# A change to a kernel

A Trainium2 kernel in raw Bass. Each change is traced through the code before it is run; then its result is given, and at the end why.

## The inputs

From the reference program:

~~~python
kernel_name = 'mk_adj_preln_d4_adj_r2_cad9c5'
~~~

The reference program's inputs, by name, type and shape:

~~~text
x: float32 [16, 512, 128]
adj: float32 [512, 512]
L0_gnn_W1: float32 [128, 128]
L0_gnn_b1: float32 [128]
L0_gnn_W2: float32 [128, 128]
L0_gnn_b2: float32 [128]
L1_gnn_Wg0: float32 [128, 128]
L1_gnn_bg0: float32 [128]
L1_gnn_Wg1: float32 [128, 128]
L1_gnn_bg1: float32 [128]
L1_gnn_Wih: float32 [4, 512, 128]
L1_gnn_Whh: float32 [4, 512, 128]
L1_gnn_bih: float32 [4, 512]
L1_gnn_bhh: float32 [4, 512]
L2_gnn_W1: float32 [256, 128]
L2_gnn_b1: float32 [256]
L2_gnn_g1: float32 [256]
L2_gnn_be1: float32 [256]
L2_gnn_W2: float32 [128, 256]
L2_gnn_b2: float32 [128]
L2_gnn_g2: float32 [128]
L2_gnn_be2: float32 [128]
L3_gnn_Wqkv: float32 [128, 384]
L3_gnn_Wo: float32 [128, 128]
~~~

## The kernel

This version passes the check below. Parts that the changes do not touch are left out, as marked.

~~~python
from contextlib import ExitStack, contextmanager
import concourse.bass as bass
from concourse import mybir
F32=mybir.dt.float32
ALU=mybir.AluOpType
ACT=mybir.ActivationFunctionType
AX=mybir.AxisListType
P=128
N=512
NT=N//P
class Steps:
    def __init__(self, sem, base=0):
        self.sem, self.base, self.n = sem, base, 0
    def inc(self, ins):
        self.n += 1
        ins.then_inc(self.sem, 1)
    def at(self):
        return self.base + self.n
def column(ap3, i):
    return ap3[:, :, bass.ds(i, 1)].rearrange("p t o -> p (t o)")
def constants(nc, sem, ident, ones, below, sub):
    filled=sem("filled"); shaped=sem("shaped")
    with nc.Block() as block:
        @block.gpsimd
        def _(pool):
# ... lines 26 to 29 left out
            nc.gpsimd.affine_select(out=below[:],in_=below[:],compare_op=ALU.is_gt,fill=0.0,base=-1,pattern=[[P,NT],[-1,N]],channel_multiplier=1).then_inc(shaped,1)
            nc.gpsimd.affine_select(out=sub[:],in_=sub[:],compare_op=ALU.is_equal,fill=0.0,base=-1,pattern=[[P,NT],[-1,N]],channel_multiplier=1).then_inc(shaped,1)
            pool.wait_ge(shaped,3)
def laplacian(nc, sem, psum, ident, adj_dram, adj, adjT, deg, L):
    with ExitStack() as c:
        sb1=lambda n,s: c.enter_context(nc.sbuf_tensor(n,s,F32))
# ... lines 36 to 38 left out
        with nc.Block() as block:
# ... lines 40 to 55 left out
            def _(act):
                for t in range(NT):
                    act.wait_ge(tr,t+1)
                    nc.scalar.copy(adjT[:,t,:],psum[t][:]).then_inc(copied,1)
                act.wait_ge(step,5+NT)
                nc.scalar.activation(st[:,4,:],st[:,3,:],ACT.Sqrt).then_inc(rt,1)
            @block.vector
            def _(v):
                k=Steps(step)
                def link(ins):
                    k.inc(ins); v.wait_ge(step,k.at())
                v.wait_ge(loaded,16)
                nc.vector.tensor_reduce(st[:,0,:],adj[:],AX.X,ALU.add).then_inc(step,1); k.n+=1
# ... lines 69 to 86 left out
                assert k.n==DIS
# ... lines 88 to 93 left out
                        k.inc(nc.vector.scalar_tensor_tensor(out=b[:,t,t*P:(t+1)*P],in0=ident[:],scalar=st[:,3,t:t+1],in1=b[:,t,t*P:(t+1)*P],op0=ALU.mult,op1=ALU.add))
                v.wait_ge(bc,1)
                link(nc.vector.tensor_copy(row[:],psum[4][:]))
                for t in range(NT):
                    k.inc(nc.vector.scalar_tensor_tensor(out=L[:,t,:],in0=tmp[:,t,:],scalar=st[:,7,t:t+1],in1=row[:],op0=ALU.mult,op1=ALU.mult))
                    k.inc(nc.vector.tensor_tensor(LT[:,t,:],tmp2[:,t,:],row[:],ALU.mult))
                v.wait_ge(step,k.at())
                for t in range(NT):
                    link(nc.vector.scalar_tensor_tensor(out=L[:,t,:],in0=LT[:,t,:],scalar=st[:,7,t:t+1],in1=L[:,t,:],op0=ALU.mult,op1=ALU.add))
                for t in range(NT):
                    link(nc.vector.tensor_scalar(L[:,t,:],L[:,t,:],0.5,None,ALU.mult))
# ... lines 105 to 291 stand in the diff
        blk=sb1("diag_blk",[P,NT,P]); dc=sb1("d_col",[P,NT]); ab=sb1("abs_de",[P,2,N]); mx=sb1("max_de",[P,2]); ki=c.enter_context(nc.sbuf_tensor("k_int",[P,NT],mybir.dt.int32))
        step=sem("diag_step"); bc=sem("diag_bc"); io=sem("diag_iota")
        with nc.Block() as block:
            @block.gpsimd
            def _(pool):
                nc.gpsimd.iota(ki[:],[[P,NT]],base=0,channel_multiplier=1).then_inc(io,1)
            @block.tensor
            def _(pe):
                pe.wait_ge(step,NT+1)
                for t in range(NT):
                    ins=nc.tensor.matmul(psum[0][:,t*P:(t+1)*P],dc[:,t:t+1].broadcast_to([P,P]),ident[:],start=True,stop=True)
                ins.then_inc(bc,1)
            @block.vector
            def _(v):
                k=Steps(step)
                def link(ins):
                    k.inc(ins); v.wait_ge(step,k.at())
                for t in range(NT):
                    k.inc(nc.vector.tensor_tensor(blk[:,t,:],A_cols[:,t,t*P:(t+1)*P],ident[:],ALU.mult))
                v.wait_ge(step,k.at())
                link(nc.vector.tensor_reduce(dc[:],blk[:],AX.X,ALU.add))
                v.wait_ge(io,1)
                k.inc(nc.vector.tensor_copy(k_index[:],ki[:]))
                k.inc(nc.vector.memset(e[:,0:1],0.0))
                k.inc(nc.vector.memset(e[:,N:N+1],0.0))
                link(nc.vector.tensor_scalar(e[:,1:N],esub[:,0:N-1],-1.0,None,ALU.mult))
                v.wait_ge(bc,1)
                link(nc.vector.tensor_copy(d[:],psum[0][:]))
                k.inc(nc.vector.tensor_scalar(neg_d[:],d[:],-1.0,None,ALU.mult))
                link(nc.vector.scalar_tensor_tensor(out=neg_e2[:],in0=e[:],scalar=-1.0,in1=e[:],op0=ALU.mult,op1=ALU.mult))
                k.inc(nc.vector.tensor_scalar(neg_e2[:],neg_e2[:],-E2_MIN,None,ALU.min))
                k.inc(nc.vector.scalar_tensor_tensor(out=ab[:,0,:],in0=d[:],scalar=-1.0,in1=d[:],op0=ALU.mult,op1=ALU.max))
                link(nc.vector.scalar_tensor_tensor(out=ab[:,1,:],in0=e[:,0:N],scalar=-1.0,in1=e[:,0:N],op0=ALU.mult,op1=ALU.max))
                link(nc.vector.tensor_reduce(mx[:],ab[:],AX.X,ALU.max))
                link(nc.vector.scalar_tensor_tensor(out=bound[:],in0=mx[:,1:2],scalar=2.0,in1=mx[:,0:1],op0=ALU.mult,op1=ALU.add))
                link(nc.vector.tensor_scalar(bound[:],bound[:],1.001,1e-20,ALU.mult,ALU.add))
# ... lines 328 to 330 left out
UNROLL=16
LEVELS=5
LANES=1+LEVELS
LEAF=N>>LEVELS
PIVOT=1e-30
E2_MIN=1e-36
def eigenvalues(nc, sem, psum, ident, neg_d, neg_e2, bound, k_index, lam):
    with ExitStack() as c:
        sb1=lambda n,s: c.enter_context(nc.sbuf_tensor(n,s,F32))
# ... lines 340 to 343 left out
        step=sem("sturm_step"); points=sem("points_ready"); xd_ready=sem("x_less_d_ready"); swp=sem("sturm_row"); io=sem("grid_iota"); ready=sem("pivots_ready"); counted=sem("pivots_counted"); flagged=sem("pivots_flagged"); gcount=sem("grid_counted"); gps=sem("grid_ps")
# ... lines 345 to 348 left out
        with nc.Block() as block:
# ... lines 350 to 376 left out
            def _(act):
                def sweep(s):
                    for h in range(HALVES):
                        act.wait_ge(ready,s*HALVES+(h+1))
                        if h>=2: act.wait_ge(counted,s*HALVES+(h-1))
                        nc.scalar.activation(flag[:,h%2],ring[:,h%2].rearrange("p a u k -> p (a u k)"),ACT.Sign,bias=pivot[:,0:1]).then_inc(flagged,1)
# ... lines 383 to 385 left out
            def _(v):
                k=Steps(step)
                def link(ins):
                    k.inc(ins); v.wait_ge(step,k.at())
                def counts(s):
# ... lines 391 to 394 left out
                    for h in range(HALVES):
                        v.wait_ge(xd_ready,s*HALVES+(h+1))
                        for u in range(UNROLL):
                            for op in range(2):
                                for dr in range(2):
                                    a=h*UNROLL+u
                                    slot=u if dr==0 else UNROLL-1-u
                                    if at[dr]: v.wait_ge(swp,at[dr])
                                    R,S=rr[:,dr],ring[:,h%2,dr,slot,:]
# ... lines 404 to 457 left out
def eigenvectors(nc, sem, psum, ident, d, e, lam, Z, Zt):
    with ExitStack() as c:
        sb1=lambda n,s: c.enter_context(nc.sbuf_tensor(n,s,F32))
        LW=LANES*NT
# ... lines 462 to 469 left out
        DEEP=4
        LD=[[psum[2*i+dr][:,0:LEAF*LW] for dr in range(2)] for i in range(DEEP)]
        with nc.Block() as block:
# ... lines 473 to 483 left out
            def _(v):
                k=Steps(step)
                def link(ins):
                    k.inc(ins); v.wait_ge(step,k.at())
# ... lines 488 to 497 left out
                for l in range(1,LANES):
                    h=N>>l; n=(1<<l)-1; m=h//LEAF
                    k.inc(nc.vector.memset(ek[:,h:N:h,l],0.0))
                    cut=ea[:,h:N:h].unsqueeze(2).broadcast_to([P,n,NT])
# ... lines 502 to 540 left out
def vectors_from_factors(nc, sem, psum, ident, d, e, lam, fac, ek, Z, Zt):
    with ExitStack() as c:
        sb1=lambda n,s: c.enter_context(nc.sbuf_tensor(n,s,F32))
# ... lines 544 to 546 left out
        step=sem("vec2_step"); io=sem("vec2_iota"); bc=sem("lam_bc"); sq=sem("norm2_ready"); rt=sem("norm_root"); zt_ready=sem("zt_ready"); zp=sem("z_ps")
        sc=lambda j: s4[:,j,:]
        MN,MXP,NRM,Y,R,INV,ZL,RHO,VU,VAL,ACTV,REM,SGN,T0,T1=range(15)
        with nc.Block() as block:
# ... lines 551 to 572 left out
            def _(v):
                k=Steps(step)
                def link(ins):
                    k.inc(ins); v.wait_ge(step,k.at())
# ... lines 577 to 624 left out
                for l in range(1,LANES):
                    h=N>>l; nb=N//(2*h)
                    sweep(l)
                    C,V_,I=cz[:,:,0:nb],cv[:,:,0:nb],ind[:,:,0:nb]
                    below=lambda b: b[:,:,h-1:N:2*h]
# ... lines 630 to 659 left out
def back_transform(nc, sem, psum, ident, V, tau, U, UT):
    with ExitStack() as c:
        sb1=lambda n,s: c.enter_context(nc.sbuf_tensor(n,s,F32))
# ... lines 663 to 665 left out
        with nc.Block() as block:
# ... lines 667 to 716 left out
            def _(v):
                n=Steps(ps); k=Steps(dv)
                loc=sem("bt_local"); ll=Steps(loc)
                def link(ins):
                    k.inc(ins); v.wait_ge(dv,k.at())
                v.wait_ge(mk,2)
                v.wait_ge(ps,3*NT)
# ... lines 724 to 730 left out
                v.wait_ge(ps,3*NT+1)
                link(nc.vector.tensor_copy(MT[0][:].rearrange("p b c -> p (b c)"),psum[6][:]))
                link(nc.vector.tensor_tensor(TT[0][:],MT[0][:],ident[:].unsqueeze(1).broadcast_to([P,NT,P]),ALU.add))
                for q in range(1,7):
                    o=(q-1)%2
                    v.wait_ge(ps,3*NT+1+2*(q-1)+1)
                    link(nc.vector.tensor_copy(M[1-o][:].rearrange("p b c -> p (b c)"),psum[0][:]))
                    link(nc.vector.tensor_copy(MT[1-o][:].rearrange("p b c -> p (b c)"),psum[1][:]))
                    v.wait_ge(ps,3*NT+1+2*q)
# ... lines 740 to 743 left out
                for x,b in enumerate(reversed(range(NT))):
                    v.wait_ge(ps,p0+3*x+1)
                    link(nc.vector.tensor_copy(W[:],psum[3][:]))
                    v.wait_ge(ps,p0+3*x+2)
                    link(nc.vector.tensor_copy(W2[:],psum[7][:]))
                    v.wait_ge(ps,p0+3*x+3)
                    for t in range(b,NT):
                        ins=nc.vector.tensor_tensor(U[:,t,:],U[:,t,:],psum[t if t<3 else 4][:],ALU.subtract)
                        if t<NT-1: ll.inc(ins); v.wait_ge(loc,ll.at())
                    link(ins)
                for t in range(NT):
                    v.wait_ge(ps,p0+3*NT+t+1)
                    link(nc.vector.tensor_copy(UT[:,t,:],psum[5 if t==3 else t][:]))
def symmetric_eigenvectors(nc, sem, psum, ident, ones, adj_dram, adj, adjT, deg, U, UT):
    with ExitStack() as c:
        def scope():
            stack=c.enter_context(ExitStack())
            return stack, lambda name,shape: stack.enter_context(nc.sbuf_tensor(name,shape,F32))
        _,sb=scope()
        A=UT; V=sb("V",[P,NT,N]); tau=sb("tau",[P,N]); d=sb("d",[P,N]); e=sb("e",[P,N+1]); lam=sb("lam",[P,NT])
        subdiagonal,sb=scope()
        esub=sb("esub",[P,N])
        masks,sb=scope()
# ... lines 767 to 777 stand in the diff
        back_transform(nc,sem,psum,ident,V,tau,U,UT)
B=16
D=128
GROUP=4
EPS=1e-5
MAX_SKIP=4
def batch(ap4, b):
    return ap4[:, :, bass.ds(b, 1), :].rearrange("p t o d -> p t (o d)")
def load_parameters(nc, sem, psum, ident, prm, w):
    with ExitStack() as c:
        sb1=lambda n,s: c.enter_context(nc.sbuf_tensor(n,s,F32))
        rows=sb1("param_rows",[NROWS,P]); lw=[sb1("wih_in",[P,16,P]),sb1("whh_in",[P,16,P])]; w1=sb1("l2w1_in",[P,2,P]); w2=sb1("l2w2_in",[P,2*P])
        ld=sem("param_loaded"); tp=sem("param_ps"); ev=sem("param_done")
        with nc.Block() as block:
            @block.sync
            def _(sp):
                n=0
                def get(dst,src):
                    sp.dma_start(dst,src).then_inc(ld,16)
                for t in range(NT):
                    get(w["X"][:,t],prm["x"][:,t*P:(t+1)*P,:].rearrange("b p d -> p b d"))
                for name,(r,k) in ROWS.items():
                    src=prm[name]
                    src=src.rearrange("a (g j) -> (a g) j",j=P) if len(src.shape)==2 else src.rearrange("(g j) -> g j",j=P)
# ... lines 802 to 826 left out
            def _(v):
                for q in range(8):
                    v.wait_ge(tp,q+1)
                    dst=(w["WihT"],w["WhhT"])[q//4][:,(q%4)*4:(q%4)*4+4,:].rearrange("p g k -> p (g k)")
                    nc.vector.tensor_scalar(dst,psum[q][:],(1.0,0.5)[q//4],None,ALU.mult).then_inc(ev,1)
                v.wait_ge(tp,9)
                nc.vector.tensor_copy(w["cols"][:],psum[0][:,0:NROWS]).then_inc(ev,1)
# ... lines 834 to 837 left out
                nc.vector.tensor_tensor(w["gate_bias"][:,0],w["cols"][:,0:16],w["cols"][:,16:32],ALU.add).then_inc(ev,1)
# ... lines 839 to 841 left out
ROWS={"L1_gnn_bih":(0,16),"L1_gnn_bhh":(16,16),"L0_gnn_b1":(32,1),"L2_gnn_b1":(33,2),"L2_gnn_g1":(35,2),"L2_gnn_be1":(37,2),"L2_gnn_b2":(39,1),"L2_gnn_g2":(40,1),"L2_gnn_be2":(41,1),"L1_gnn_bg0":(42,1)}
NROWS=43
NLOADS=NT+len(ROWS)+4+6+2
def layernorm_relu(nc, sem, tag, X, H):
    with ExitStack() as c:
        sb1=lambda n,s: c.enter_context(nc.sbuf_tensor(n+tag,s,F32))
        bs=sb1("ln_bn",[P,NT,B,6]); st=sb1("ln_stats",[P,8,NT,B])
        stats=sem("ln_stats"+tag); step=sem("ln_step"+tag); vr=sem("ln_var"+tag); rt=sem("ln_root"+tag); co=sem("ln_coef"+tag); ou=sem("ln_out"+tag); last=sem("ln_last"+tag)
        MEAN,DIF,VAR,Y,Q,RS,NB=range(7)
        ACT_T=NT-1
        with nc.Block() as block:
# ... lines 853 to 855 left out
                def link(ins):
                    k.inc(ins); v.wait_ge(step,k.at())
# ... lines 858 to 891 left out
            def _(act):
                def root(t):
# ... lines 894 to 906 left out
def two_layers(nc, sem, tag, psum, H, M1, W1, b1, bias1, W2, b2row, M2, X=None, HT=None):
    with ExitStack() as c:
        sb1=lambda n,s: c.enter_context(nc.sbuf_tensor(n+tag,s,F32))
# ... lines 910 to 913 left out
        AGG,HID,OUT,Y=psum[0:2],psum[2:4],psum[4:6],psum[6:8]
# ... lines 915 to 1002 left out
def lstm_pass(nc, sem, psum, p, HT, WihT, WhhT, gate_bias):
# ... lines 1004 to 1006 left out
    cols=512 if whole else 2*per_batch
# ... lines 1008 to 1017 left out
    with ExitStack() as c:
        sb1=lambda n,s: c.enter_context(nc.sbuf_tensor(n+tag,s,F32))
        gt=sb1("gates",[P,2,4,cols]); C=sb1("cell2",[P,2,cols]); th=sb1("tanh_c",[P,2,cols]); h2=sb1("state2",[P,2,cols]); fa=sb1("forget",[P,2,cols]); ia=sb1("input",[P,2,cols])
        gates_ps=sem("gates_ps"+tag); gates_sb=sem("gates_sb"+tag); cell=sem("cell"+tag); tc=sem("tanh_c"+tag); st=sem("state"+tag); outd=sem("window_out"+tag); loc=sem("lstm_step"+tag)
        I,F_,G,O=range(4)
# ... lines 1023 to 1099 left out
def add_transposed(nc, sem, tag, psum, ident, HT, X, scale=None, bias=None):
    with ExitStack() as c:
        sb1=lambda n,s: c.enter_context(nc.sbuf_tensor(n+tag,s,F32))
# ... lines 1103 to 1131 left out
        sb1=lambda n,s: c.enter_context(nc.sbuf_tensor(n,s,F32))
        st=sb1("gm_stats",[P,6,NT]); row=sb1("gm_row",[P,N]); rs=sb1("gm_rowsum",[P,NT])
        step=sem("gm_step"); rt=sem("gm_root"); ps=sem("gm_ps"); dg=sem("gm_deg")
# ... lines 1135 to 1151 left out
                def link(ins):
                    k.inc(ins); v.wait_ge(step,k.at())
# ... lines 1154 to 1172 left out
def batchnorm_layers(nc, sem, psum, ident, H, HQ, AhT, W1T, W2T, cols, X):
    with ExitStack() as c:
        sb1=lambda n,s: c.enter_context(nc.sbuf_tensor(n,s,F32))
        Pm=sb1("pre1",[P,2,B,N]); st1=sb1("bn_stats1",[P,2,B,6]); st2=sb1("bn_stats2",[P,B,6]); ag=sb1("bn_aggr",[P,3,2]); co=sb1("bn_coef",[P,8,3]); scl=sb1("bn_scale",[P,3]); bia=sb1("bn_bias",[P,3])
        def coefficients(tag, lo, hi, stats):
# ... lines 1178 to 1180 left out
            VAR,Y,R,Z,RS=(co[:,i,lo:hi] for i in range(5))
# ... lines 1182 to 1189 left out
                    def link(ins):
                        k.inc(ins); v.wait_ge(step,k.at())
# ... lines 1192 to 1277 left out
        sb1=lambda n,s: c.enter_context(nc.sbuf_tensor(n,s,F32))
# ... lines 1279 to 1407 left out
def semaphores(nc):
    made=[]
    def sem(name):
        made.append(nc.alloc_semaphore(name=name)); return made[-1]
# ... lines 1412 to 1418 left out
        psum=[c.enter_context(nc.psum_tensor(f"ps{i}",[P,512],F32)) for i in range(8)]
        ident=sb("ident",[P,P]); ones=sb("ones",[P,P]); deg=sb("deg",[P,NT])
# ... lines 1421 to 1423 left out
        w={"X":sb("x",[P,NT,B,D]),"WihT":sb("WihT",[P,16,P]),"WhhT":sb("WhhT",[P,16,P]),"cols":sb("param_cols",[P,NROWS]),"L2W1T":sb("L2W1T",[P,2*P]),"L2W2T":sb("L2W2T",[P,2*P]),"gate_bias":sb("gate_bias",[P,2,16]),
           "L0_gnn_b2":sb("l0b2_row",[P,D]),"L1_gnn_bg1":sb("bg1_row",[P,D])}
        for n in ("L0_gnn_W1","L0_gnn_W2","L1_gnn_Wg0","L1_gnn_Wg1","L3_gnn_Wo"): w[n]=sb(n,[P,P])
        w["L3_gnn_Wqkv"]=sb("Wqkv",[P,3*P])
        parts=ExitStack(); sem=parts.enter_context(semaphores(nc))
        load_parameters(nc,sem,psum,ident,args,w)
        X=w["X"]; H=sb("h",[P,NT,B,D]); cols=w["cols"]
# ... lines 1431 to 1463 left out
~~~

## The check

Each version is built for the chip and then run in the instruction-level simulator with its race detector on. The run must end, and the outputs must be finite and agree with the reference within bounds. A version can fail by a data race, a semaphore race, a deadlock, NaN or inf, wrong values, a read of memory that it has not written, or a refusal by the build. The simulator fills memory that was never written with NaN and refuses most reads of bytes that still belong to an earlier tile. The race detector takes semaphore waits and drains, with what follows from them, as order. Queue order serves between TensorE's matmuls and transposes, except in the row-tile case below; on another engine it does not order a compute instruction's write after an earlier compute instruction's read, whatever the distance. It also counts as data races, when nothing orders them, two engines on one PSUM bank and 32-partition quadrant, reads included; two matmuls from different row tiles of one tiling mode into one bank and quadrant; and two Pool instructions in which different Q7 cores both read or both write the same 16 partitions, the cores being counted from each operand's start partition. A wait on an engine's compute instruction covers its earlier compute instructions. Most reads of SBUF or PSUM bytes last written under another tensor's name are refused, padding included.

## Change 1, to the kernel above

~~~diff
--- before.py
+++ after.py
@@ -105,187 +105,273 @@
                 for t in range(NT):
                     link(nc.vector.tensor_tensor(L[:,t,t*P:(t+1)*P],L[:,t,t*P:(t+1)*P],ident[:],ALU.subtract))
 DIS=6+NT+8
-STEPS=16
-GAPS=((0,2,1,2,1,2,3),(0,3,0,1,1,1,2),(0,3,0,1,1,0,0),(0,1,0,1,0,0,0))
-def tridiagonalise(nc, sem, psum, ident, ones, below, sub, A, V, tau, esub, cols):
+PANEL=8
+DELTA=1e-12
+TINY=1e-30
+def panel_block(p): return PANEL*p//P
+def panel_lag(p): return 3 if panel_block(p)<2 else 2
+def version(m):
+    v=0
+    while PANEL*(v+1)+panel_lag(v)<=m: v+=1
+    return v
+def slot(m):
+    return PANEL-1-m%PANEL if m//PANEL%2==0 else PANEL+m%PANEL
+def pending(m):
+    s=[slot(q) for q in range(max(1,PANEL*version(m)),m)]
+    return (min(s),max(s)+1) if s else None
+def copies_of(v):
+    return sum(NT-panel_block(p) for p in range(v))
+def tridiagonalise(nc, sem, psum, ident, ones, below, sub, A0, A1_, V, tau, esub):
     with ExitStack() as c:
         sb1=lambda n,s: c.enter_context(nc.sbuf_tensor(n,s,F32))
-        acol=sb1("next_col",[P,NT]); acol0=sb1("next_col_part",[P,NT]); cn=sb1("A_col",[P,NT]); xp=sb1("x_and_alpha",[P,2,NT]); vc=sb1("v_col",[P,NT]); nvt=sb1("neg_tau_v",[P,NT]); pr=sb1("p_row_col",[P,NT])
-        px=sb1("A_x_col",[P,NT]); pc=sb1("p_col",[P,NT]); ntp=sb1("neg_tau_p",[P,NT]); junk=sb1("products",[P,NT,N]); small=sb1("small_products",[P,5,NT]); nrm=sb1("norm_parts",[P,3]); dots=sb1("dot_parts",[P,2]); s=sb1("refl",[P,16]); has_refl=sb1("has_reflector",[P,N]); mb=sb1("below_cols",[P,NT,STEPS]); ms=sb1("sub_cols",[P,NT,STEPS]); tiny=sb1("tiny",[P,1])
-        x_ready=sem("x_ready"); norm_ps=sem("norm_ps"); xrow_ps=sem("xrow_ps"); s2_ps=sem("s2_ps"); root=sem("root"); col_kept=sem("col_kept"); Acol_ready=sem("Acol_ready"); refl_ready=sem("refl_ready"); kept=sem("refl_kept")
-        Ax_ps=sem("Ax_ps"); dots_ready=sem("dots_ready"); dots_ps=sem("dots_ps"); prow_ps=sem("prow_ps"); a_ready=sem("a_ready"); ds=sem("dve_step"); col_ready=sem("col_ready"); cleared=sem("cleared"); alphas_ready=sem("alphas_ready"); alphas_ps=sem("alphas_ps"); pr_ready=sem("p_row_ready")
-        xc=xp[:,0]
-        NS,PC,KP,XR0,XR1,PR,SP=psum[0:7]
-        XR=(XR0,XR1)
-        Y,R,T2,H,G,A1,N2,T0,NTAU,NTA,NTK,SC=range(12)
-        col=lambda j: s[:,j:j+1]
-        steps_of=lambda b: P if b<NT-1 else P-1
-        def rows_of(dst,src,b):
-            for t in range(b,NT):
-                ins=nc.tensor.transpose(dst[:,t*P:(t+1)*P],src[:,t:t+1].broadcast_to([P,P]),ident[:])
-            return ins
+        SPREAD=32; CW=1+2*SPREAD
+        XG=sb1("x_and_pairs",[P,NT,CW]); prod=sb1("pair_products",[P,NT,2,2*PANEL]); gp=sb1("pair_parts",[P,2,2*PANEL]); cprod=sb1("correction_products",[P,2,NT,4*PANEL]); cor=sb1("correction",[P,2,NT])
+        sq=sb1("small_products",[P,2,NT]); nrm=sb1("norm_part",[P,1]); dp=sb1("dot_part",[P,1]); px=sb1("A_x_col",[P,NT]); YC=sb1("y_and_A_col",[P,NT,2]); xm=sb1("x_below",[P,NT]); xt=sb1("x_scaled",[P,NT]); ym=sb1("y_below",[P,NT]); yq=sb1("y_scaled",[P,NT]); pc=sb1("p_col",[P,NT]); w1=sb1("w_part",[P,NT]); ubh=sb1("half_bu",[P,NT])
+        junk=sb1("products",[P,NT,N]); s=sb1("refl",[P,2,16]); tiny=sb1("tiny",[P,1]); dsub=sb1("delta_sub",[P,NT,N])
+        gta=sb1("pairs_rows",[SPREAD+PANEL,N]); gtb=sb1("pairs_rows_neg",[SPREAD+PANEL,N])
+        x_ready=sem("x_ready"); nrm_ready=sem("norm_part_ready"); gp_ready=sem("pair_parts_ready"); u_ready=sem("u_and_beta_ready"); y_ready=sem("y_and_A_col_ready"); dp_ready=sem("dot_part_ready"); w_ready=sem("w_ready"); ds=sem("dve_step")
+        xrow_ps=sem("xrow_ps"); s2_ps=sem("s2_ps"); sel_ps=sem("alpha_and_rows_ps"); Ax_ps=sem("Ax_ps"); at_ps=sem("y_at_pivot_ps"); dot_ps=sem("x_dot_y_ps"); master=sem("A_in_psum"); gt_ps=sem("pairs_rows_ps"); up_ps=sem("A_updated_ps"); rest_ps=sem("rest_ps")
+        root=sem("root"); ub_ready=sem("bu_ready"); ubh_ready=sem("half_bu_ready"); kept=sem("refl_kept"); gt_copied=sem("pairs_rows_copied"); A_copied=sem("A_copied"); squares=sem("rest_squares")
+        MA=psum[0:4]
+        XR,AT=psum[4],psum[4][:,0:2]
+        GT,PCOL=psum[5],psum[5][:,0:1]
+        NORM,DOTS=psum[6][:,0:CW],(psum[6][:,CW:CW+2],psum[0][:,0:2])
+        ROWS,GDOT=psum[7][:,0:CW],psum[7][:,2*CW:3*CW]
+        by_kind=lambda a: a.rearrange("p (e s) -> p e s",s=SPREAD)
+        A=(A0,A1_)
+        Y,R,H,T2,K_,E1,ES=range(7)
+        A1=7
+        M_,N2_,S_=8,9,10
+        TQ,T0,Q=11,12,13
+        LAST=N-1
+        PANELS=N//PANEL
+        on_pe=({0:2,1:2,2:2,3:3})
+        def tile_rows(b): return slice(b,NT)
         with nc.Block() as block:
             @block.tensor
             def _(pe):
-                pe.wait_ge(cleared,1)
-                rows_of(XR[1],xc,0).then_inc(xrow_ps,1)
-                rows_of(PR,pr,0).then_inc(prow_ps,1)
-                def step(i, u, b):
-                    pe.wait_ge(x_ready,i+1)
-                    nc.tensor.matmul(SP[:,0:1],ones[:],nrm[:,0:1],start=True,stop=True).then_inc(s2_ps,1)
-                    nc.tensor.matmul(NS[:,0:2],ones[:],nrm[:,1:3],start=True,stop=True).then_inc(norm_ps,1)
-                    rows_of(XR[u%2],xc,b).then_inc(xrow_ps,1)
-                    for m in range(NT-2,b-1,-1):
-                        pe.wait_ge(a_ready,i*NT+(NT-1-m))
-                        for t in range(NT-1,m,-1):
-                            ins=nc.tensor.matmul(PC[:,m:m+1],A[:,t,m*P:(m+1)*P],xc[:,t:t+1],start=t==NT-1,stop=t==m+1)
-                    if b<NT-1: ins.then_inc(Ax_ps,1)
-                    pe.wait_ge(dots_ready,i+1)
-                    nc.tensor.matmul(KP[:,0:2],ones[:],dots[:],start=True,stop=True).then_inc(dots_ps,1)
-                    pe.wait_ge(pr_ready,i+1)
-                    rows_of(PR,pr,b).then_inc(prow_ps,1)
-                for b in range(NT):
-                    bodies,rest=divmod(steps_of(b),STEPS)
-                    with pe.Fori(0,bodies) as j:
-                        for u in range(STEPS): step(j*STEPS+(b*P+u),u,b)
-                    for u in range(rest): step(b*P+bodies*STEPS+u,u,b)
-                pe.wait_ge(alphas_ready,1)
-                for t in range(NT):
-                    ins=nc.tensor.matmul(NS[:],ones[:],junk[:,t,:],start=t==0,stop=t==NT-1)
-                ins.then_inc(alphas_ps,1)
+                pe.wait_ge(x_ready,1)
+                for t in range(NT):
+                    nc.tensor.matmul(MA[t][:],ident[:],A0[:,t,:],start=True,stop=True).then_inc(master,1)
+                def transposed(p):
+                    lo=1+PANEL*(p%2)
+                    for t in range(panel_block(p),NT):
+                        for r in (0,SPREAD):
+                            ins=nc.tensor.matmul(GT[r:r+PANEL,t*P:(t+1)*P],XG[:,t,lo+r:lo+r+PANEL],ident[:],start=True,stop=True)
+                    ins.then_inc(gt_ps,1)
+                def updated(p, t):
+                    c0=PANEL*p
+                    pe.wait_ge(gt_copied,4*p+4)
+                    pe.wait_ge(A_copied,copies_of(p))
+                    nc.tensor.matmul(MA[t][:,c0:N],gta[:,t*P:(t+1)*P],gtb[:,c0:N],start=False,stop=True,skip_group_check=True).then_inc(up_ps,1)
+                def update_pieces(m):
+                    p=m//PANEL-1; j=m%PANEL
+                    if p<0 or j>=panel_lag(p): return [],[]
+                    tiles=list(range(panel_block(p),NT))
+                    if j==0: return [],[lambda: transposed(p)]
+                    up=[(lambda t=t: updated(p,t)) for t in tiles]
+                    if panel_lag(p)==2: return [],up
+                    if j==1: return [],up[:-2]
+                    return up[-2:-1],up[-1:]
+                for m in range(1,N):
+                    b=m//P; a=A[version(m)%2]; L=pending(m); hi=1+SPREAD+L[1] if L else 1; DOT=DOTS[b>=2]
+                    at=ident[:,m%P:m%P+1].broadcast_to([P,P])
+                    after_Ax,after_dot=update_pieces(m)
+                    def multiply():
+                        pe.wait_ge(A_copied,copies_of(version(m)))
+                        if m>PANEL: pe.wait_ge(gt_copied,4*((m-1)//PANEL))
+                        for t in range(on_pe[b],NT):
+                            ins=nc.tensor.matmul(PCOL,a[:,t,(NT-1)*P:N],XG[:,t,0:1],start=t==on_pe[b],stop=t==NT-1)
+                        ins.then_inc(Ax_ps,1)
+                    wide=b<NT-1
+                    pe.wait_ge(x_ready,m)
+                    if wide:
+                        for t in range(b,NT):
+                            ins=nc.tensor.transpose(XR[:,t*P:(t+1)*P],XG[:,t,0:1].broadcast_to([P,P]),ident[:])
+                        ins.then_inc(xrow_ps,1)
+                        pe.wait_ge(nrm_ready,m)
+                        nc.tensor.matmul(NORM[:,0:1],ones[:],nrm[:],start=True,stop=True).then_inc(s2_ps,1)
+                    else:
+                        if L: pe.wait_ge(w_ready,m-1); pe.wait_ge(ub_ready,m-1)
+                        nc.tensor.matmul(NORM[:,0:hi],XG[:,NT-1,0:1].broadcast_to([P,P]),XG[:,NT-1,0:hi],start=True,stop=True).then_inc(s2_ps,1)
+                        multiply()
+                    if wide and L:
+                        pe.wait_ge(gp_ready,m-1)
+                        nc.tensor.matmul(by_kind(GDOT[:,1:CW])[:,:,L[0]:L[1]],ones[:],gp[:,:,L[0]:L[1]],start=True,stop=True)
+                    if L: pe.wait_ge(w_ready,m-1); pe.wait_ge(ub_ready,m-1)
+                    nc.tensor.matmul(ROWS[:,0:hi],at,XG[:,b,0:hi],start=True,stop=True).then_inc(sel_ps,1)
+                    if wide: multiply()
+                    for piece in after_Ax: piece()
+                    pe.wait_ge(y_ready,m)
+                    if b==NT-1:
+                        nc.tensor.matmul(DOT,XG[:,NT-1,0:1].broadcast_to([P,P]),YC[:,NT-1,:],start=True,stop=True).then_inc(dot_ps,1)
+                    nc.tensor.matmul(AT,at,YC[:,b,:],start=True,stop=True).then_inc(at_ps,1)
+                    if b<NT-1:
+                        pe.wait_ge(dp_ready,m)
+                        nc.tensor.matmul(DOT[:,0:1],ones[:],dp[:],start=True,stop=True).then_inc(dot_ps,1)
+                    for piece in after_dot: piece()
+                p=PANELS-1
+                pe.wait_ge(w_ready,LAST); pe.wait_ge(ub_ready,LAST)
+                transposed(p)
+                updated(p,NT-1)
+                for t in range(NT):
+                    pe.wait_ge(squares,t+1)
+                    ins=nc.tensor.matmul(XR[:],ones[:],dsub[:,t,:],start=t==0,stop=t==NT-1)
+                ins.then_inc(rest_ps,1)
             @block.scalar
             def _(act):
-                def keep(i):
-                    act.wait_ge(s2_ps,i+1)
-                    nc.scalar.activation(col(Y),SP[:,0:1],ACT.Sqrt,bias=tiny[:,0:1]).then_inc(root,1)
-                    nc.scalar.copy(column(cols,i),acol[:]).then_inc(col_kept,1)
-                    act.wait_ge(a_ready,i*NT+NT)
-                    nc.scalar.copy(cn[:],column(A,i+1)).then_inc(Acol_ready,1)
-                    act.wait_ge(refl_ready,i+1)
-                    nc.scalar.copy(column(V,i),vc[:]).then_inc(kept,1)
-                    nc.scalar.activation(tau[:,bass.ds(i,1)],col(NTAU),ACT.Copy,scale=-1.0).then_inc(kept,1)
-                    nc.scalar.copy(esub[:,bass.ds(i,1)],col(A1)).then_inc(kept,1)
-                with act.Fori(0,N-1) as i:
-                    keep(i)
-                act.wait_ge(col_ready,N-1)
-                nc.scalar.copy(cols[:,:,N-1],acol[:]).then_inc(col_kept,1)
-                act.wait_ge(col_kept,N); act.wait_ge(kept,3*(N-1))
+                def rows_copied(p):
+                    c0=panel_block(p)*P
+                    act.wait_ge(gt_ps,p+1)
+                    for dst,src in ((0,SPREAD),(SPREAD,0)):
+                        nc.scalar.copy(gta[src:src+PANEL,c0:N],GT[src:src+PANEL,c0:N]).then_inc(gt_copied,1)
+                        nc.scalar.activation(gtb[dst:dst+PANEL,c0:N],GT[src:src+PANEL,c0:N],ACT.Copy,scale=-1.0).then_inc(gt_copied,1)
+                def tile_copied(p, t):
+                    c0=PANEL*p
+                    act.wait_ge(up_ps,copies_of(p)+(t-panel_block(p)+1))
+                    nc.scalar.copy(A[(p+1)%2][:,t,c0:N],MA[t][:,c0:N]).then_inc(A_copied,1)
+                def root_of(m):
+                    act.wait_ge(s2_ps,m)
+                    nc.scalar.activation(s[:,m%2,Y:Y+1],NORM[:,0:1],ACT.Sqrt,bias=tiny[:,0:1]).then_inc(root,1)
+                def pieces(m):
+                    p=m//PANEL-1; j=m%PANEL
+                    if p<0 or j>=panel_lag(p): return [],[]
+                    tiles=list(range(panel_block(p),NT))
+                    if j==0: return [],[lambda: rows_copied(p)]
+                    up=[(lambda t=t: tile_copied(p,t)) for t in tiles]
+                    if panel_lag(p)==2: return [],up
+                    if j==1: return [],up[:-2]
+                    return up[-2:-1],up[-1:]
+                root_of(1)
+                for m in range(1,N):
+                    i=m-1; b=m//P; sl=slice(b,NT); u=m%2; U_=1+slot(m)
+                    first,second=pieces(m)
+                    act.wait_ge(u_ready,m)
+                    nc.scalar.activation(XG[:,sl,U_],V[:,sl,i],ACT.Copy,scale=s[:,u,T0:T0+1]).then_inc(ub_ready,1)
+                    nc.scalar.copy(tau[:,i:i+1],s[:,u,T0:T0+1]).then_inc(kept,1)
+                    nc.scalar.copy(esub[:,i:i+1],s[:,u,S_:S_+1]).then_inc(kept,1)
+                    act.wait_ge(ub_ready,m)
+                    nc.scalar.activation(ubh[:,sl],XG[:,sl,U_],ACT.Copy,scale=-0.5).then_inc(ubh_ready,1)
+                    for piece in first: piece()
+                    if m<LAST: root_of(m+1)
+                    for piece in second: piece()
+                p=PANELS-1
+                rows_copied(p); tile_copied(p,NT-1)
+                act.wait_ge(A_copied,copies_of(PANELS)); act.wait_ge(kept,2*LAST)
             @block.vector
             def _(v):
                 k=Steps(ds)
                 def link(ins):
                     k.inc(ins); v.wait_ge(ds,k.at())
-                for b_ in (pr,xc,nvt,ntp,V[:,:,N-1],tau[:,N-1:N],esub[:,N-1:N]):
-                    k.inc(nc.vector.memset(b_[:],0.0))
-                k.inc(nc.vector.memset(tiny[:],1e-30))
-                nc.vector.tensor_copy(acol[:],A[:,:,0]).then_inc(cleared,1)
-                v.wait_ge(cleared,1); v.wait_ge(xrow_ps,1); v.wait_ge(ds,k.at())
-                ahead=[None]
-                def step(i, u, b):
-                    tiles=list(range(b,NT))
-                    sl=slice(b,NT)
-                    done={NT-1:ahead[0]}
-                    def update(half,t):
-                        a=A[:,t,b*P:(t+1)*P]; w=slice(b*P,(t+1)*P)
-                        if half=="x":
-                            xrow=XR[u%2 if t==NT-1 else 1-u%2]
-                            k.inc(nc.vector.scalar_tensor_tensor(out=a,in0=xrow[:,w],scalar=ntp[:,t:t+1],in1=a,op0=ALU.mult,op1=ALU.add))
-                            done[t]=k.at()
-                        else:
-                            if t==NT-1: v.wait_ge(prow_ps,i+1)
-                            if done[t] is not None: v.wait_ge(ds,done[t])
-                            ins=nc.vector.scalar_tensor_tensor(out=a,in0=PR[:,w],scalar=nvt[:,t:t+1],in1=a,op0=ALU.mult,op1=ALU.add)
-                            ins.then_inc(a_ready,1 if t>b else b+1)
-                    def multiply(t):
-                        if t==NT-1: v.wait_ge(xrow_ps,i+2); v.wait_ge(a_ready,i*NT+NT)
-                        k.inc(nc.vector.tensor_tensor_reduce(out=junk[:,t,b*P:(t+1)*P],in0=XR[u%2][:,b*P:(t+1)*P],in1=A[:,t,b*P:(t+1)*P],scale=1.0,scalar=0.0,op0=ALU.mult,op1=ALU.add,accum_out=px[:,t:t+1]))
-                    n=len(tiles)
-                    xs=[("x",t) for t in tiles[-2::-1]]; ps=[("p",t) for t in reversed(tiles)]
-                    long_ops=xs[:n-2 if n>2 else 1]+ps[:1]+xs[n-2 if n>2 else 1:]+ps[1:]+[("m",t) for t in reversed(tiles)]
-                    at=[0]
-                    def long(count):
-                        for half,t in long_ops[at[0]:at[0]+count]:
-                            multiply(t) if half=="m" else update(half,t)
-                        at[0]+=count
-                    G0,G1,G2,G3,G4,G5,G6=GAPS[b]
-                    long(G0)
-                    v.wait_ge(ds,k.at())
-                    k.inc(nc.vector.tensor_tensor(xc[:],acol[:],mb[:,:,u],ALU.mult))
-                    k.inc(nc.vector.tensor_tensor_reduce(out=xp[:,1],in0=acol[:],in1=ms[:,:,u],scale=1.0,scalar=0.0,op0=ALU.mult,op1=ALU.add,accum_out=nrm[:,1:2]))
-                    v.wait_ge(ds,k.at()-1)
-                    k.inc(nc.vector.tensor_tensor_reduce(out=small[:,1],in0=xc[:],in1=xc[:],scale=1.0,scalar=0.0,op0=ALU.mult,op1=ALU.add,accum_out=nrm[:,2:3]))
-                    v.wait_ge(ds,k.at()-1)
-                    nc.vector.tensor_tensor_reduce(out=small[:,2:4],in0=xp[:],in1=xp[:],scale=1.0,scalar=0.0,op0=ALU.mult,op1=ALU.add,accum_out=nrm[:,0:1]).then_inc(x_ready,1)
-                    long(G1)
-                    ALPHA,REST=NS[:,0:1],NS[:,1:2]
-                    long(G2)
-                    v.wait_ge(root,i+1)
+                k.inc(nc.vector.memset(XG[:],0.0)); k.inc(nc.vector.memset(tiny[:],TINY))
+                for b_ in (V[:,:,N-1],tau[:,N-1:N],esub[:,N-1:N]): k.inc(nc.vector.memset(b_,0.0))
+                k.inc(nc.vector.memset(gta[:],0.0)); k.inc(nc.vector.memset(gtb[:],0.0))
+                link(nc.vector.tensor_scalar(dsub[:],sub[:],DELTA,None,ALU.mult))
+                link(nc.vector.tensor_tensor(xm[:],A0[:,:,0],below[:,:,0],ALU.mult))
+                nc.vector.tensor_tensor(XG[:,:,0],xm[:],dsub[:,:,0],ALU.add).then_inc(x_ready,1)
+                last_w=[None]
+                def step(m):
+                    i=m-1; b=m//P; sl=slice(b,NT); NB=NT-b; u=m%2; a=A[version(m)%2]; L=pending(m)
+                    col=lambda j: s[:,u,j:j+1]
+                    x=XG[:,sl,0]; wide=b<NT-1
+                    ALPHA=ROWS[:,0:1]; S2=NORM[:,0:1]; DOT=DOTS[b>=2]
+                    n=L[1]-L[0] if L else 0
+                    pairs=lambda: XG[:,sl,1:CW].rearrange("p t (e s) -> p t e s",s=SPREAD)[:,:,:,L[0]:L[1]]
+                    longs=[(t,m,N) for t in range(b,NT-1)]
+                    if on_pe[b]*P>m and b<2: longs.append((NT-1,m,on_pe[b]*P))
+                    part3=len(longs)>NT-1-b
+                    def multiply(count):
+                        for _ in range(min(count,len(longs))):
+                            t,lo,hi=longs.pop(0)
+                            k.inc(nc.vector.tensor_tensor_reduce(out=junk[:,t,lo:hi],in0=XR[:,lo:hi],in1=a[:,t,lo:hi],scale=1.0,scalar=0.0,op0=ALU.mult,op1=ALU.add,accum_out=px[:,t:t+1]))
+                    v.wait_ge(x_ready,m)
+                    if wide:
+                        nc.vector.tensor_tensor_reduce(out=sq[:,0,sl],in0=x,in1=x,scale=1.0,scalar=0.0,op0=ALU.mult,op1=ALU.add,accum_out=nrm[:]).then_inc(nrm_ready,1)
+                        if L:
+                            v.wait_ge(w_ready,m-1); v.wait_ge(ub_ready,m-1)
+                            k.inc(nc.vector.tensor_tensor(prod[:,sl,:,0:n],pairs(),x.unsqueeze(2).unsqueeze(3).broadcast_to([P,NB,2,n]),ALU.mult)); prod_at=k.at()
+                    k.inc(nc.vector.tensor_tensor(xm[:,sl],x,below[:,sl,m],ALU.mult))
+                    if wide and L:
+                        v.wait_ge(ds,prod_at)
+                        nc.vector.tensor_reduce(gp[:,:,L[0]:L[1]],prod[:,sl,:,0:n].rearrange("p t e s -> p e s t"),AX.X,ALU.add).then_inc(gp_ready,1)
+                    if wide:
+                        v.wait_ge(xrow_ps,m); v.wait_ge(A_copied,copies_of(version(m)))
+                        multiply(2)
+                    v.wait_ge(root,m)
                     k.inc(nc.vector.reciprocal(col(R),col(Y))); r_at=k.at()
-                    v.wait_ge(norm_ps,i+1)
+                    v.wait_ge(sel_ps,m)
                     k.inc(nc.vector.tensor_scalar(col(H),ALPHA,0.0,0.5,ALU.is_ge,ALU.subtract))
-                    k.inc(nc.vector.tensor_scalar(col(G),REST,0.0,-1.0,ALU.is_gt,ALU.mult))
-                    v.wait_ge(ds,r_at)
-                    link(nc.vector.scalar_tensor_tensor(out=col(T2),in0=col(R),scalar=SP[:,0:1],in1=col(Y),op0=ALU.mult,op1=ALU.add))
+                    multiply(1)
+                    v.wait_ge(ds,r_at); v.wait_ge(s2_ps,m)
+                    k.inc(nc.vector.scalar_tensor_tensor(out=col(T2),in0=col(R),scalar=S2,in1=col(Y),op0=ALU.mult,op1=ALU.add)); t2_at=k.at()
+                    multiply(4)
+                    def correct():
+                        if not L: return
+                        for q,vals in enumerate((GDOT if wide else NORM,ROWS)):
+                            other=by_kind(vals[:,1:CW])[:,::-1,L[0]:L[1]]
+                            k.inc(nc.vector.tensor_tensor(cprod[:,q,sl,0:2*n].rearrange("p t (e s) -> p t e s",e=2),pairs(),other.unsqueeze(1).broadcast_to([P,NB,2,n]),ALU.mult))
+                    correct(); prod_at=k.at()
+                    v.wait_ge(ds,t2_at)
                     k.inc(nc.vector.scalar_tensor_tensor(out=col(A1),in0=col(T2),scalar=col(H),in1=ALPHA,op0=ALU.mult,op1=ALU.add))
-                    a1_at=k.at()
-                    long(G3)
-                    v.wait_ge(ds,a1_at)
-                    k.inc(nc.vector.scalar_tensor_tensor(out=col(N2),in0=col(T2),scalar=col(H),in1=col(A1),op0=ALU.mult,op1=ALU.mult)); n2_at=k.at()
-                    v.wait_ge(col_kept,i+1)
-                    k.inc(nc.vector.scalar_tensor_tensor(out=vc[:],in0=ms[:,:,u],scalar=col(A1),in1=xc[:],op0=ALU.mult,op1=ALU.add))
-                    long(G4)
-                    v.wait_ge(ds,n2_at)
-                    k.inc(nc.vector.reciprocal(col(T0),col(N2))); t0_at=k.at()
-                    long(G5)
-                    v.wait_ge(ds,t0_at)
-                    nc.vector.tensor_tensor(col(NTAU),col(T0),col(G),ALU.mult).then_inc(refl_ready,1)
-                    long(G6)
-                    assert at[0]==3*n-1
-                    if b<NT-1:
-                        v.wait_ge(Ax_ps,i+1); v.wait_ge(ds,k.at())
-                        k.inc(nc.vector.tensor_tensor(px[:,b:NT-1],px[:,b:NT-1],PC[:,b:NT-1],ALU.add))
-                    v.wait_ge(Acol_ready,i+1); v.wait_ge(ds,k.at())
-                    k.inc(nc.vector.scalar_tensor_tensor(out=pc[:,sl],in0=cn[:,sl],scalar=col(A1),in1=px[:,sl],op0=ALU.mult,op1=ALU.add)); pc_at=k.at()
-                    v.wait_ge(refl_ready,i+1)
-                    k.inc(nc.vector.tensor_tensor(col(NTA),col(NTAU),col(A1),ALU.mult))
-                    v.wait_ge(ds,pc_at)
-                    k.inc(nc.vector.tensor_tensor_reduce(out=small[:,0,sl],in0=pc[:,sl],in1=ms[:,sl,u],scale=1.0,scalar=0.0,op0=ALU.mult,op1=ALU.add,accum_out=dots[:,1:2]))
-                    nc.vector.tensor_tensor_reduce(out=small[:,4,sl],in0=pc[:,sl],in1=vc[:,sl],scale=1.0,scalar=0.0,op0=ALU.mult,op1=ALU.add,accum_out=dots[:,0:1]).then_inc(dots_ready,1)
-                    k.inc(nc.vector.tensor_tensor(ntp[:,sl],pc[:,sl],col(NTAU).broadcast_to([P,NT-b]),ALU.mult)); ntp_at=k.at()
-                    k.inc(nc.vector.tensor_tensor(nvt[:,sl],vc[:,sl],col(NTAU).broadcast_to([P,NT-b]),ALU.mult))
-                    v.wait_ge(ds,ntp_at)
-                    k.inc(nc.vector.scalar_tensor_tensor(out=acol0[:,sl],in0=ntp[:,sl],scalar=col(A1),in1=cn[:,sl],op0=ALU.mult,op1=ALU.add)); acol0_at=k.at()
-                    update("x",NT-1); ahead[0]=k.at()
-                    v.wait_ge(dots_ps,i+1); v.wait_ge(ds,acol0_at)
-                    k.inc(nc.vector.tensor_tensor(col(NTK),col(NTAU),KP[:,0:1],ALU.mult)); ntk_at=k.at()
-                    k.inc(nc.vector.scalar_tensor_tensor(out=col(SC),in0=col(NTA),scalar=KP[:,0:1],in1=KP[:,1:2],op0=ALU.mult,op1=ALU.add)); sc_at=k.at()
-                    v.wait_ge(ds,ntk_at)
-                    nc.vector.scalar_tensor_tensor(out=pr[:,sl],in0=xc[:,sl],scalar=col(NTK),in1=pc[:,sl],op0=ALU.mult,op1=ALU.add).then_inc(pr_ready,1)
-                    v.wait_ge(ds,sc_at)
-                    nc.vector.scalar_tensor_tensor(out=acol[:,sl],in0=nvt[:,sl],scalar=col(SC),in1=acol0[:,sl],op0=ALU.mult,op1=ALU.add).then_inc(col_ready,1)
-                    v.wait_ge(col_ready,i+1)
-                for b in range(NT):
-                    bodies,rest=divmod(steps_of(b),STEPS)
-                    def masks(i,n):
-                        k.inc(nc.vector.tensor_copy(mb[:,:,0:n],below[:,:,bass.ds(i,n)]))
-                        k.inc(nc.vector.tensor_copy(ms[:,:,0:n],sub[:,:,bass.ds(i,n)]))
-                    with v.Fori(0,bodies) as j:
-                        v.sem_clear(ds); k.n=0; ahead[0]=None
-                        masks(j*STEPS+b*P,STEPS)
-                        for u in range(STEPS): step(j*STEPS+(b*P+u),u,b)
-                        v.wait_ge(ds,k.at())
-                    if rest:
-                        v.sem_clear(ds); k.n=0; ahead[0]=None
-                        masks(b*P+bodies*STEPS,rest)
-                        for u in range(rest): step(b*P+bodies*STEPS+u,u,b)
-                        v.wait_ge(ds,k.at())
-                v.wait_ge(col_kept,N); v.wait_ge(kept,3*(N-1))
+                    k.inc(nc.vector.tensor_tensor(col(S_),col(T2),col(H),ALU.mult)); s_at=k.at()
+                    if L:
+                        v.wait_ge(ds,prod_at)
+                        k.inc(nc.vector.tensor_reduce(cor[:,:,sl],cprod[:,:,sl,0:2*n],AX.X,ALU.add)); cor_at=k.at()
+                    v.wait_ge(Ax_ps,m); v.wait_ge(ds,s_at)
+                    if part3:
+                        k.inc(nc.vector.tensor_tensor(px[:,NT-1:NT],px[:,NT-1:NT],PCOL,ALU.add)); cor_at=k.at()
+                    k.inc(nc.vector.tensor_tensor(col(M_),col(A1),S2,ALU.mult))
+                    k.inc(nc.vector.tensor_tensor(col(N2_),col(A1),col(S_),ALU.mult)); den_at=k.at()
+                    v.wait_ge(ds,max(cor_at,s_at) if L or part3 else s_at)
+                    def less(out, in0, t, q):
+                        if L: return nc.vector.tensor_tensor(out,in0,cor[:,q,t],ALU.subtract)
+                        return nc.vector.tensor_copy(out,in0)
+                    cut=NT if part3 else NT-1
+                    if cut>b: k.inc(less(YC[:,b:cut,0],px[:,b:cut],slice(b,cut),0))
+                    if not part3: k.inc(less(YC[:,NT-1:NT,0],PCOL,slice(NT-1,NT),0))
+                    less(YC[:,sl,1],a[:,sl,m],sl,1).then_inc(y_ready,1)
+                    y,cc=YC[:,sl,0],YC[:,sl,1]
+                    v.wait_ge(y_ready,m)
+                    if wide:
+                        nc.vector.tensor_tensor_reduce(out=sq[:,1,sl],in0=x,in1=y,scale=1.0,scalar=0.0,op0=ALU.mult,op1=ALU.add,accum_out=dp[:]).then_inc(dp_ready,1)
+                    v.wait_ge(ds,den_at)
+                    k.inc(nc.vector.reciprocal(s[:,u,TQ:TQ+3],s[:,u,M_:M_+3])); inv_at=k.at()
+                    k.inc(nc.vector.tensor_tensor(ym[:,sl],y,below[:,sl,m],ALU.mult)); ym_at=k.at()
+                    nc.vector.scalar_tensor_tensor(out=V[:,sl,i],in0=sub[:,sl,i],scalar=col(S_),in1=x,op0=ALU.mult,op1=ALU.add).then_inc(u_ready,1)
+                    v.wait_ge(ds,inv_at)
+                    k.inc(nc.vector.tensor_tensor(xt[:,sl],xm[:,sl],col(TQ).broadcast_to([P,NB]),ALU.mult))
+                    v.wait_ge(ds,ym_at)
+                    k.inc(nc.vector.scalar_tensor_tensor(out=yq[:,sl],in0=ym[:,sl],scalar=col(Q),in1=dsub[:,sl,m],op0=ALU.mult,op1=ALU.subtract)); yq_at=k.at()
+                    k.inc(nc.vector.scalar_tensor_tensor(out=pc[:,sl],in0=cc,scalar=col(S_),in1=y,op0=ALU.mult,op1=ALU.add)); pc_at=k.at()
+                    D2,C1=AT[:,0:1],AT[:,1:2]
+                    v.wait_ge(at_ps,m)
+                    k.inc(nc.vector.scalar_tensor_tensor(out=col(E1),in0=col(S_),scalar=C1,in1=D2,op0=ALU.mult,op1=ALU.add)); e1_at=k.at()
+                    v.wait_ge(dot_ps,m)
+                    k.inc(nc.vector.scalar_tensor_tensor(out=col(K_),in0=col(S_),scalar=D2,in1=DOT[:,0:1],op0=ALU.mult,op1=ALU.add)); k_at=k.at()
+                    v.wait_ge(ds,e1_at)
+                    k.inc(nc.vector.tensor_tensor(col(ES),col(E1),col(S_),ALU.mult)); es_at=k.at()
+                    v.wait_ge(ds,k_at)
+                    if m<LAST:
+                        nc.vector.scalar_tensor_tensor(out=XG[:,sl,0],in0=xt[:,sl],scalar=col(K_),in1=yq[:,sl],op0=ALU.mult,op1=ALU.subtract).then_inc(x_ready,1)
+                    v.wait_ge(ds,es_at); v.wait_ge(ubh_ready,m)
+                    link(nc.vector.scalar_tensor_tensor(out=w1[:,sl],in0=ubh[:,sl],scalar=col(ES),in1=pc[:,sl],op0=ALU.mult,op1=ALU.add))
+                    nc.vector.scalar_tensor_tensor(out=XG[:,sl,1+SPREAD+slot(m)],in0=ubh[:,sl],scalar=col(K_),in1=w1[:,sl],op0=ALU.mult,op1=ALU.add).then_inc(w_ready,1)
+                for m in range(1,N):
+                    if m%64==0: v.wait_ge(ds,k.at()); v.sem_clear(ds); k.n=0
+                    step(m)
+                v.wait_ge(A_copied,copies_of(PANELS)); v.wait_ge(kept,2*LAST); v.wait_ge(ds,k.at())
                 v.sem_clear(ds); k.n=0
-                nc.vector.tensor_tensor(junk[:],cols[:],sub[:],ALU.mult).then_inc(alphas_ready,1)
-                link(nc.vector.tensor_scalar(has_refl[:],tau[:],0.0,None,ALU.is_gt))
-                link(nc.vector.tensor_tensor(esub[:],esub[:],has_refl[:],ALU.mult))
-                v.wait_ge(alphas_ps,1)
-                link(nc.vector.tensor_tensor(esub[:],esub[:],NS[:],ALU.subtract))
+                rest=junk[:,0]
+                for t in range(NT):
+                    link(nc.vector.tensor_tensor(dsub[:,t],below[:,t],sub[:,t],ALU.subtract))
+                    link(nc.vector.tensor_tensor(dsub[:,t],dsub[:,t],V[:,t],ALU.mult))
+                    nc.vector.tensor_tensor(dsub[:,t],dsub[:,t],dsub[:,t],ALU.mult).then_inc(squares,1)
+                v.wait_ge(rest_ps,1)
+                link(nc.vector.tensor_scalar(rest,XR[:],0.0,None,ALU.is_gt))
+                link(nc.vector.tensor_tensor(tau[:],tau[:],rest,ALU.mult))
+                link(nc.vector.tensor_scalar(rest,rest,2.0,-1.0,ALU.mult,ALU.add))
+                link(nc.vector.tensor_tensor(esub[:],esub[:],rest,ALU.mult))
+                link(nc.vector.tensor_tensor(esub[:,1:N],esub[:,1:N],rest[:,0:N-1],ALU.mult))
 def diagonal_rows(nc, sem, psum, ident, A_cols, esub, d, e, neg_d, neg_e2, bound, k_index):
     with ExitStack() as c:
         sb1=lambda n,s: c.enter_context(nc.sbuf_tensor(n,s,F32))
@@ -767,11 +853,11 @@
         below=sb("below",[P,NT,N]); sub=sb("sub",[P,NT,N])
         constants(nc,sem,ident,ones,below,sub)
         laplacian(nc,sem,psum,ident,adj_dram,adj,adjT,deg,A)
-        tridiagonalise(nc,sem,psum,ident,ones,below,sub,A,V,tau,esub,U)
+        tridiagonalise(nc,sem,psum,ident,ones,below,sub,A,U,V,tau,esub)
         masks.close()
         tables,sb=scope()
         neg_d=sb("neg_d",[P,N]); neg_e2=sb("neg_e2",[P,N+1]); bound=sb("bound",[P,1]); eigen_index=sb("eigen_index",[P,NT])
-        diagonal_rows(nc,sem,psum,ident,U,esub,d,e,neg_d,neg_e2,bound,eigen_index)
+        diagonal_rows(nc,sem,psum,ident,A,esub,d,e,neg_d,neg_e2,bound,eigen_index)
         eigenvalues(nc,sem,psum,ident,neg_d,neg_e2,bound,eigen_index,lam)
         tables.close(); subdiagonal.close()
         eigenvectors(nc,sem,psum,ident,d,e,lam,U,UT)
~~~

### Trace

Step 1. Hunks in order.
- Constants: STEPS and GAPS give way to PANEL=8, `panel_lag`, `version`, `slot`, `pending` and `copies_of`.
- `tridiagonalise` drops `cols` and takes two matrices, A0 and A1_. Working buffers: XG (x plus two sets of 16 pair columns), prod, gp, cprod, cor, YC, dsub, gta/gtb.
- PSUM: MA is banks 0-3, XR/AT bank 4, GT/PCOL bank 5, NORM and DOTS[0] bank 6, ROWS/GDOT bank 7. DOTS[1] is in bank 0.
- PE, ACT and DVE programs are rewritten, unrolled over m=1..511, with new semaphores.
- Call sites: `tridiagonalise(...,A,U,V,...)`, so A0=UT storage and A1_=U. `diagonal_rows` now takes `A` instead of `U`.

Step 2. Helpers by hand. Panels 0-31 have lag 3, later ones lag 2. version(1)=0, version(10)=0, version(11)=1, version(19)=2. slot(1)=6, slot(7)=0, slot(8)=8, slot(15)=15, slot(16)=7, slot(17)=6. pending(18) covers q=8..17, slots 6..15, giving (6,16), n=10. pending(26) covers 16..25: slots 7..0, 8, 9, giving (0,10). Both ranges are contiguous, n stays at most 10, and prod (16) and cprod (32 against 2n=20) hold it.

Step 3. Does the transposed panel match its pairs? `lo=1+PANEL*(p%2)`: panel 0 takes slots 0-7 (m=1..7, slot 7 still zero from the memset), panel 1 takes slots 8-15. It is issued at m=8(p+1), after the wait on w_ready and ub_ready for m-1, since L is non-empty there. Is slot 7 overwritten too early at m=16? ACT writes it after u_ready(16), long after gt_ps for panel 0. No loss.

Step 4. Update arithmetic. gta rows 0-7 hold bu and rows 32-39 hold w; gtb rows 0-7 hold -w and rows 32-39 hold -bu; rows 8-31 are zero by memset. The product is -(bu wᵀ + w buᵀ). MA[t] was opened by `start=True` in its own bank, so `start=False` accumulates. DOTS[1] in bank 0 clears bits by `start=True`, but it starts at m=256, and tile 0 is last updated for panel 15, around m=130. The Trainium skill's PSUM page limits that clear to one bank, so MA[1..3] keep their bits.

Step 5. Bank conflicts. Bank 5: ACT reads GT after transposed(p); the next PCOL matmul waits `gt_copied>=4*((m-1)//PANEL)`, which is 4 at m=9, when panel 0 has given exactly 4. DVE read PCOL before y_ready, and transposed comes after that. Bank 6: ACT's root reads NORM after x_ready(m+1), by which time DVE has waited k_at, its DOT read. DVE reads S2 only after root. PE's DOT write follows dp_ready, behind the M_ read. Bank 4: AT follows y_ready, which covers the XR reads; the next XR write follows x_ready(m+1), after e1_at and k_at. Bank 7: the next GDOT or ROWS write follows x_ready(m+1). MA: PE's updated(p) waits copies_of(p), so ACT has left those banks.

Step 6. Waits and deadlock. At m=11, `copies_of(1)`=4 must be met before the multiply. Panel 0 pieces: transposed at m=8, tiles 0 and 1 at m=9, tiles 2 and 3 at m=10. ACT has the same split. All come before m=11. At the end, panel 63 is transposed and tile 3 updated, reaching copies_of(64). root_of(m+1) precedes `second`, and PE issues the s2 matmul of m+1 after the pieces of m; those pieces wait only for earlier ACT work or for gt_copied from the previous step's second list. At m=10, updated(0,2) is in after_Ax on PE and its copy is in `first` on ACT: consistent. No cycle appears.

Step 7. Scratch reuse. s alternates by m%2; ACT's tau and esub copies precede ubh_ready(m), which DVE waits for before step m+2. The reciprocal maps columns 8,9,10 to 11,12,13: 1/M, 1/N2 (T0) and 1/S (Q), as named. ds is waited on by DVE alone before each clear.

Step 8. Multiply coverage. At b=0, DVE takes rows 0,1,2 across m..512 and row tile 3 across m..256; PE adds x tiles 2 and 3 to column block 3, covering 256..512. At b=2, DVE does tile 2 and PE does tile 3's outputs from tiles 2 and 3. At b=3, PE takes tile 3. Each entry is counted once.

Step 9. Where does the final diagonal live? `tile_copied` writes `A[(p+1)%2][:,t,c0:N]` with `c0=PANEL*p`. Trips:
- p=0: A1_ columns 0..511, version 1 (pairs 1..7).
- p=1: A0 columns 8..511, version 2.
- p=2: A1_ columns 16..511.
- p=3: A0 columns 24..511.
- p=63: A0 columns 504..511, tile 3.

So A0 columns 0..7 are never rewritten, and A0 columns 16..23 were last written by p=1, with pairs up to 15 only.

Step 10. Does that matter? Entry (j,j) needs pairs 1..j; a later pair has u_j=0 and leaves it alone. For j=1, pair 1 is needed, and it first appears in version 1, in A1_. For j=17, pairs 16 and 17 are in version 3, again in A1_. For j=9, pairs through 15 are in A0 from p=1, right. Every even panel, half of the 512 columns, thus has its final diagonal in U only (its first column lacks pair 8p, except j=0).

Step 11. Does anything repair it? The tail of the DVE program touches dsub, tau, rest and esub, never A0. ACT ends with panel 63, and PE's updates do too. `diagonal_rows(...,A,...)` builds `blk` from `A_cols[:,t,t*P:(t+1)*P]` times ident, all from A0, and reduces it to d. Hence d[1] is the original Laplacian entry rather than the tridiagonal one, and about half of d is stale. All those bytes are written and finite: the read is legal and ordered after the Block.

Step 12. Consequence. esub and V are right, since each step reads column m of `a` and corrects it by the pending pairs; only d is wrong. The eigenvalues and vectors then belong to another tridiagonal matrix, and back_transform gives U that does not diagonalise the Laplacian. The later use of U is in lines left out, but the network takes it as the spectral basis, so the output should move well beyond bounds. Sturm counts with finite d and guarded pivots offer no obvious NaN.

Step 13. Weighing. Semaphores, banks and slots traced clean; the stale diagonal is certain on every schedule. The forecast is finite but wrong values, with leftover doubt in the unseen consumer and in a race missed in the long program.

Verdict before the run: it gives wrong values (chance of passing: 10 in 100).

### Result

The version read memory that it had not written, or went out of bounds.

~~~text
RuntimeError: Attempt to read data for sbuf tensor V (id: 13) accessed memory that's partially uninitialized
~~~

## Trying a fix

The message names `V` as partly unwritten. Step m stores only `V[:,sl,i]` with `sl=slice(b,NT)`, and the start clears only `V[:,:,N-1]`. From m=128 on, tile 0 of column m-1 is never written; tiles 1 and 2 follow at 256 and 384. The new tail reads whole tiles: `dsub[:,t]` times `V[:,t]`. Clearing all of `V` first supplies those zeros and also serves `back_transform`. Two value slips stand behind it. `below` keeps row > column+1, but the new x must hold row column+1 and the tail forms `below` minus `sub`, so the base must be 0. Step 10's stale diagonal also holds: even panels finish in `A1_`. Copying their diagonal-block columns to `A0` repairs it where all copies are already awaited.

~~~diff
--- before.py
+++ after.py
@@ -28,5 +28,5 @@
             pool.wait_ge(filled,4)
             nc.gpsimd.affine_select(out=ident[:],in_=ident[:],compare_op=ALU.is_equal,fill=0.0,base=0,pattern=[[-1,P]],channel_multiplier=1).then_inc(shaped,1)
-            nc.gpsimd.affine_select(out=below[:],in_=below[:],compare_op=ALU.is_gt,fill=0.0,base=-1,pattern=[[P,NT],[-1,N]],channel_multiplier=1).then_inc(shaped,1)
+            nc.gpsimd.affine_select(out=below[:],in_=below[:],compare_op=ALU.is_gt,fill=0.0,base=0,pattern=[[P,NT],[-1,N]],channel_multiplier=1).then_inc(shaped,1)
             nc.gpsimd.affine_select(out=sub[:],in_=sub[:],compare_op=ALU.is_equal,fill=0.0,base=-1,pattern=[[P,NT],[-1,N]],channel_multiplier=1).then_inc(shaped,1)
             pool.wait_ge(shaped,3)
@@ -265,5 +265,5 @@
                     k.inc(ins); v.wait_ge(ds,k.at())
                 k.inc(nc.vector.memset(XG[:],0.0)); k.inc(nc.vector.memset(tiny[:],TINY))
-                for b_ in (V[:,:,N-1],tau[:,N-1:N],esub[:,N-1:N]): k.inc(nc.vector.memset(b_,0.0))
+                for b_ in (V[:],tau[:,N-1:N],esub[:,N-1:N]): k.inc(nc.vector.memset(b_,0.0))
                 k.inc(nc.vector.memset(gta[:],0.0)); k.inc(nc.vector.memset(gtb[:],0.0))
                 link(nc.vector.tensor_scalar(dsub[:],sub[:],DELTA,None,ALU.mult))
@@ -362,4 +362,7 @@
                 v.wait_ge(A_copied,copies_of(PANELS)); v.wait_ge(kept,2*LAST); v.wait_ge(ds,k.at())
                 v.sem_clear(ds); k.n=0
+                for t in range(NT):
+                    even=lambda a: a[:,t,t*P:(t+1)*P].rearrange("p (q e) -> p q e",e=2*PANEL)[:,:,0:PANEL]
+                    link(nc.vector.tensor_copy(even(A0),even(A1_)))
                 rest=junk[:,0]
                 for t in range(NT):
~~~

The full clear is awaited before any reflector is stored, so every `V` byte of the tail read is written. The copies follow `copies_of(PANELS)`; `A1_` holds each even panel's diagonal block by then, and the last matrix reads precede them. Base 0 makes x include its pivot row, as S, M and the tail need. The buffers keep their sizes. The remaining risks are a left-out line that shapes `below`, rounding in the new recurrence, and races that the first failure hid. Chance of passing: 69 in 100.

The patched version passed the check.

The run confirms that the three edits together satisfy the check; it was not run on a chip. Clearing `V[:]` cures the read and gives up nothing of the change. No run tested `base=0` or the copies of the even panels alone. "The base must be 0" is too strong: the consumers' masks could add `sub` instead. That the clear "also serves `back_transform`" is a guess, since its reads of `V` are left out.

## Why change 1 failed

The rule is that every element covered by a VectorE read such as the tail's `V[:,t]` needs an earlier write; it comes from the stated check. Before the change, `nc.scalar.copy(column(V,i),vc[:])` wrote all four tiles of each column, and `xc` and `vc` were computed over all tiles, so the rows above a reflector held zeros.

A second rule concerns the mask. The old code kept the pivot apart in `xp[:,1]`, by `ms`, and added it through `A1`, so `below` rightly left it out. The new V is `sub` times `S_` plus x, so x must itself hold the pivot. With `base=-1` the next pivot would be only DELTA.

On a chip (not run) leftover bytes would be read. In the tail both masks are zero there, so finite leftovers vanish and NaN or inf would not. `back_transform` also takes V, but its V reads are left out, so harm from this fault is unclear.

The trace in hindsight. Step 11 lists the tail as touching "dsub, tau, rest and esub" and omits its read of `V[:,t]`. No step asked who writes all of V, though the removed full-column copy and the new `V[:,sl,i]` were both printed. One trip at m=128 would have shown tile 0 skipped.

Step 12's "esub and V are right" is also false. `below` keeps rows above n+1, so `below[:,sl,m]` clears row m+1, the next pivot entry, and `below[:,:,0]` drops row 1 at the start. The patched version sets `base=0`.

The stale diagonal of steps 9 to 11 stands by the arithmetic (not run alone). The failing run stopped at V, and `diagonal_rows` comes later still, so neither value fault could show in it.

To carry over. When a full-column write becomes a write over a shrinking slice such as `slice(b,NT)`, find every later read that reaches beyond that slice, of a tile, a column or the whole tensor, and list which of the elements it covers no earlier write or memset covers, starting at the first step where the slice shrinks.
